# A change to a kernel

A Trainium2 kernel in Tile. Each change is traced through the code before it is run; then its result is given, and at the end why.

## The kernel

This version passes the check below. Parts that the changes do not touch are left out, as marked.

~~~python
from contextlib import ExitStack
import concourse.bass as bass
import concourse.tile as tile
from concourse import mybir
from concourse.masks import make_identity
from concourse._compat import with_exitstack
F32 = mybir.dt.float32
I32 = mybir.dt.int32
U32 = mybir.dt.uint32
AF = mybir.ActivationFunctionType
ALU = mybir.AluOpType
AX = mybir.AxisListType
PSUM = bass.MemoryType.PSUM
DRAM = bass.MemoryType.DRAM
P = 128
GJ = 7
GT = P * GJ
KS = 7
PAD = 3
@with_exitstack
def conv_attn_hybrid_kernel(
    ctx: ExitStack,
# ... lines 23 to 44 left out
):
    nc = tc.nc
    N, C, H, W = x.shape
    HW = H * W
    T = N * HW
    E = Wg.shape[1]
    FF = W1.shape[2]
    NF = FF // P
    CAP = int(1.25 * T / E)
    RW = C + 1 + E
    GR = 16
    NSET = E * (E + 1) // 2
    NONE = -(-(T + NSET * (GR - 1)) // GR) * GR
    ROWS = NONE + GR
    SB = 4
    NH = 8
    HD = C // NH
# ... lines 62 to 64 left out
    NK = N // 2
    NG = T // GT
    GPP = 2 * HW // GT
    TC = T // P
    assert C == P and N % 2 == 0 and (2 * HW) % GT == 0 and CAP % GR == 0 and E == 8
    assert T < 2**24 and ROWS < 2**24
    dram = ctx.enter_context(tc.tile_pool(name="dram", bufs=1, space=DRAM))
    conv_d = dram.tile([N, C, HW], F32, name="conv_d")
    t_d = dram.tile([T, C], F32, name="t_d")
    xb_d = dram.tile([ROWS, RW], F32, name="xb_d")
    t2_d = dram.tile([N, C, HW], F32, name="t2_d")
    mk_d = dram.tile([N, E2, HW], F32, name="mk_d")
    al_d = dram.tile([T], F32, name="al_d")
    fo_d = dram.tile([N, E2, C], F32, name="fo_d")
    band_d = dram.tile([C, KS * 2 * H], F32, name="band_d")
    const = ctx.enter_context(tc.tile_pool(name="const", bufs=1))
    ident = const.tile([P, P], F32, name="ident")
    make_identity(nc, ident)
    ones = const.tile([P, P], F32, name="ones")
    nc.vector.memset(ones, 1.0)
    turn = const.tile([C, C], F32, name="turn")
# ... lines 86 to 92 left out
    most = const.tile([C, 1], F32, name="most")
# ... lines 94 to 98 left out
    eps = const.tile([P, 2], F32, name="eps")
    nc.vector.memset(eps[:, 0:1], 1e-6)
    nc.vector.memset(eps[:, 1:2], 1e-5)
    def group_rows(d, g):
        return d[g * GT : (g + 1) * GT, :].rearrange("(j p) c -> p j c", p=P)
    def over(t, n):
        return t.unsqueeze(2).to_broadcast([t.shape[0], t.shape[1], n])
    def across(t, n):
        return t.unsqueeze(1).to_broadcast([t.shape[0], n, t.shape[1]])
    def segments(gl):
        got, t0 = [], gl * GT
        while t0 < (gl + 1) * GT:
            im = t0 // HW
            n = min((gl + 1) * GT, (im + 1) * HW) - t0
            got.append((im, t0 - im * HW, t0 - gl * GT, n))
            t0 += n
        return got
    def by_tile(t):
        return t.rearrange("c (j p) -> c j p", p=P)
    def inverse(pool, ss, e, name, bufs, r):
        st = pool.tile([P, 3, GJ], F32, name=name, bufs=bufs)
        v, y, a = (st[:, i, :] for i in range(3))
        nc.scalar.activation(v, ss, AF.Identity, bias=eps[:, e : e + 1], scale=1.0 / C)
        nc.scalar.activation(y, v, AF.Ln)
        nc.scalar.activation(y, y, AF.Exp, scale=-0.5)
        yield
        nc.gpsimd.tensor_tensor(a, v, y, ALU.mult)
        nc.gpsimd.tensor_tensor(a, a, y, ALU.mult)
        nc.gpsimd.tensor_scalar(a, a, -0.5, 1.5, ALU.mult, ALU.add)
        nc.gpsimd.tensor_tensor(r, y, a, ALU.mult)
        yield
    class InOrder:
        def __init__(self, engine):
            self.engine, self.last = engine, None
        def __getattr__(self, name):
            def issue(*a, **k):
                r = getattr(self.engine, name)(*a, **k)
                if self.last is not None:
                    tc.add_manual_dep(
                        r.ins, self.last,
                        mybir.DependencyInfo(
                            mybir.DependencyClass.NoSync, mybir.DependencyReason.DATA
                        ),
                        reason="order of the text",
                    )
                self.last = r.ins.name
                return r
            return issue
    def run(steps):
        for _ in steps:
            pass
    def in_turn(works):
        works, going = iter(works), []
        while True:
            new = next(works, None)
            if new is not None:
                going.append(new)
            if not going:
                return
            going = [w for w in going if next(w, run) is not run]
    WP = W + 2 * PAD
    HP = P // 2
    NB = N // 2
    WH, CH = W // 2, C // 2
    NE, NO = (KS + 1) // 2, KS // 2
    BL = (KS - 1) * 2 * H + H
    HH, QP = H // 2, P // 4
    assert H <= HP and N % 2 == 0 and W % 2 == 0 and NB * (WH + 1) * 4 <= 2048
    assert H % 2 == 0 and HH <= QP
    with tc.tile_pool(name="cv_c", bufs=1) as cc, tc.tile_pool(
        name="cv", bufs=3
    ) as cv, tc.tile_pool(name="cv_p", bufs=8, space=PSUM) as cvp:
        wt = cc.tile([C, KS, KS], F32, name="wt")
        nc.sync.dma_start(wt.rearrange("c a b -> c (a b)"), dw_kernel.rearrange("c o a b -> c (o a b)"))
        gp = cc.tile([C, KS, 2 * H], F32, name="gp")
# ... lines 174 to 177 left out
        bias = cc.tile([P, C], F32, name="bias")
        nc.sync.dma_start(bias, dw_bias.partition_broadcast(P))
        nbuf = 3
        bands = [cc.tile([P, KS, 2 * H], F32, name=f"band{i}") for i in range(nbuf)]
        turned_bands = [cc.tile([P, KS + NO, 2, QP], F32, name=f"br{i}") for i in range(nbuf)]
        xins = [cc.tile([P, N, WP], F32, name=f"xin{i}") for i in range(nbuf)]
# ... lines 184 to 188 left out
        def products(c, part):
            bt, xi, xs = turned_bands[c % nbuf], xins[c % nbuf], sums_of_x[c]
            wide = WH + (part == 1)
            pss = [cvp.tile([P, NB, wide], F32, name="cps") for r in range(2)]
# ... lines 193 to 212 left out
        for c in range(CH):
# ... lines 214 to 232 left out
            xs = sums_of_x[c] = cv.tile([P, N, WP // 2], F32, name="xs")
# ... lines 234 to 237 left out
            ot = cv.tile([P, NB, 2, W], F32, name="ot", bufs=3)
            for r in range(2):
                cr = r * CH + c
                ea = cv.tile([P, NB, WH], F32, name="ea", bufs=4)
# ... lines 242 to 263 left out
    RO = C + C + E
    CHUNKS = ((0, 4), (4, GJ))
    chosen = ExitStack()
    ch = chosen.enter_context(tc.tile_pool(name="ch", bufs=1))
    rst = ch.tile([P, TC], F32, name="rst")
    lgs = ch.tile([P, TC, E], F32, name="lgs")
    share = ch.tile([P, TC], F32, name="share")
    negl = ch.tile([P, TC], F32, name="negl")
    kept = ch.tile([P, TC, E], F32, name="kept")
    NQ = 4
    NGR = CAP // GR + E
    NBIG = NGR // P
    NREST = NQ * (NGR - NBIG * P)
    NBLK = NBIG - (-NREST // P)
    assert NREST % 16 == 0
    pi = ch.tile([P, E, NBLK], I32, name="pi")
    code = ch.tile([P, E, E], F32, name="code")
    nc.gpsimd.memset(code, -1.0)
    upper = ch.tile([P, E, E], F32, name="upper")
# ... lines 283 to 288 left out
    base = ch.tile([P, E, E], F32, name="base")
    FQ = GR - 1
    FW = E
    assert FQ * FW <= P
    fill = ch.tile([P, E * E // FW], I32, name="fill")
    lane = ch.tile([P, 2], I32, name="lane")
# ... lines 295 to 297 left out
    lanef = ch.tile([P, 2], F32, name="lanef")
    nc.vector.tensor_copy(lanef, lane)
    count = ch.tile([P, P // E], F32, name="count")
    for i in range(P // E):
        nc.gpsimd.memset(count[:, i : i + 1], float(i))
    own = ch.tile([P, E], F32, name="own")
    nc.vector.tensor_scalar(own, count[:, :E], lanef[:, 0:1], None, ALU.is_equal)
    place = ch.tile([P, P // E], F32, name="place")
    nc.vector.tensor_scalar(place, count, lanef[:, 1:2], None, ALU.is_equal)
    bet = ch.tile([C, 1], F32, name="bet")
    rw = ch.tile([C, RO], F32, name="rw")
    cb = ch.tile([P, C + E], F32, name="cb")
    pairs = ExitStack()
    pa_ = pairs.enter_context(tc.tile_pool(name="pairs", bufs=1))
    HALF = 2.0**23
    key = pa_.tile([P, E, TC], F32, name="key")
    less = pa_.tile([P, 1], F32, name="less")
    nc.vector.memset(less, -HALF)
    first_of = pa_.tile([P, E], F32, name="first_of")
    for e in range(E):
        nc.gpsimd.memset(first_of[:, e : e + 1], float(E - e))
    with tc.tile_pool(name="rt_c", bufs=1) as cc, tc.tile_pool(
        name="rt", bufs=6
    ) as rt, tc.tile_pool(name="rt_p", bufs=8, space=PSUM) as rtp:
# ... lines 322 to 324 left out
        gam = cc.tile([C, 1], F32, name="gam")
        nc.sync.dma_start(gam, ln_gamma.unsqueeze(1))
        nc.sync.dma_start(bet, ln_beta.unsqueeze(1))
        wg = cc.tile([C, E], F32, name="wg")
        nc.sync.dma_start(wg, Wg)
        bgt = cc.tile([P, E], F32, name="bgt")
        nc.sync.dma_start(bgt, bg.partition_broadcast(P))
        jm = cc.tile([C, C], F32, name="jm")
        nc.vector.tensor_scalar(jm, ident, 1.0 / C, None, ALU.subtract)
        raw = cc.tile([C, RO], F32, name="raw")
# ... lines 335 to 337 left out
        ps = rtp.tile([P, RO], F32, name="pa", tag="pc")
# ... lines 339 to 342 left out
        ps = rtp.tile([P, RO], F32, name="pa", tag="pc")
        nc.tensor.matmul(ps, jm, raw, start=True, stop=True)
        nc.vector.tensor_copy(rw, ps)
        CE = C + E
        jl = cc.tile([C, CE], F32, name="jl")
        nc.vector.tensor_copy(jl[:, :C], jm)
        nc.vector.tensor_copy(jl[:, C:], rw[:, C + C :])
        TB, UT = 3, 4 * GJ
        NC_, NU = -(-TC // TB), TC // UT
        assert TB * CE <= 512 and NU * UT == TC
        pe, ve, ac, gp = (InOrder(e) for e in (nc.tensor, nc.vector, nc.scalar, nc.gpsimd))
        ss = cc.tile([P, TC], F32, name="ss")
# ... lines 355 to 357 left out
        def load(g):
            pr, gl = divmod(g, GPP)
            ct = cts[g] = rt.tile([C, GT], F32, name="ct")
            for im, px, col, n in segments(gl):
                nc.sync.dma_start(ct[:, col : col + n], conv_d[2 * pr + im, :, px : px + n])
        def tiles_of(c):
            return range(c * TB, min((c + 1) * TB, TC))
        def centre(c):
            ps = banks[c] = rtp.tile([P, TB, CE], F32, name="pc")
            for i, t in enumerate(tiles_of(c)):
                g, j = divmod(t, GJ)
                pe.matmul(
                    ps[:, i, :], by_tile(cts[g])[:, j, :], jl, start=True, stop=True
                )
        def squares(c):
            ps, ts = banks[c], tiles_of(c)
            if c % 2 == 0 and len(ts) == TB:
                sq = sqs[c] = rt.tile([P, TB, C], F32, name="sqs", bufs=3)
                ac.activation(sq, ps[:, :, :C], AF.Square)
                return
            for i, t in enumerate(ts):
                sq = rt.tile([P, C], F32, name="sq", bufs=2)
                ac.activation(sq, ps[:, i, :C], AF.Square, accum_out=ss[:, t : t + 1])
        def raws(c):
            ps, ts = banks.pop(c), tiles_of(c)
            ve.tensor_copy(lgs[:, ts.start : ts.stop, :], ps[:, : len(ts), C:])
            if c in sqs:
                ve.tensor_reduce(
                    ss[:, ts.start : ts.stop], sqs.pop(c), AX.X, ALU.add
                )
        def cols(u):
            return slice(u * UT, (u + 1) * UT)
        def unit(u, name, shape=None):
            if (u, name) not in per:
                per[u, name] = rt.tile(shape or [P, UT], F32, name=name)
            return per[u, name]
        def inverse_root(u):
            v, y = unit(u, "v"), unit(u, "y")
            ac.activation(v, ss[:, cols(u)], AF.Identity, bias=eps[:, 0:1], scale=1.0 / C)
            ac.activation(y, v, AF.Ln)
            ac.activation(y, y, AF.Exp, scale=-0.5)
        def scaled(u):
            v, y, r, lg = unit(u, "v"), unit(u, "y"), rst[:, cols(u)], lgs[:, cols(u), :]
            gp.tensor_tensor(v, v, y, ALU.mult)
            gp.tensor_tensor(v, v, y, ALU.mult)
            gp.tensor_scalar(v, v, -0.5, 1.5, ALU.mult, ALU.add)
            gp.tensor_tensor(r, y, v, ALU.mult)
            gp.tensor_tensor(lg, lg, over(r, E), ALU.mult)
            gp.tensor_tensor(lg, lg, across(cb[:, C:], UT), ALU.add)
        def same(out, a, b):
            ve.tensor_tensor(out, a, over(b, E), ALU.is_equal)
        def ranked(w):
            gp.tensor_tensor(w, w, across(first_of, UT), ALU.mult)
        def first_marks(u):
            lg = lgs[:, cols(u), :]
            ve.tensor_reduce(unit(u, "m0"), lg, AX.X, ALU.max)
            same(unit(u, "w0", u3), lg, unit(u, "m0"))
        def first_ranks(u):
            ranked(unit(u, "w0"))
        def first_one(u):
            ve.tensor_reduce(unit(u, "i0"), unit(u, "w0"), AX.X, ALU.max)
            same(unit(u, "w0"), unit(u, "w0"), unit(u, "i0"))
        def others(u):
            rest = unit(u, "rest", u3)
            ve.scalar_tensor_tensor(
                rest, unit(u, "w0"), -3.0e38, lgs[:, cols(u), :], ALU.mult, ALU.add
            )
            ve.tensor_reduce(unit(u, "m1"), rest, AX.X, ALU.max)
        def second_marks(u):
            same(unit(u, "rest"), unit(u, "rest"), unit(u, "m1"))
        def second_ranks(u):
            ranked(unit(u, "rest"))
        def second_one(u):
            ve.tensor_reduce(unit(u, "i1"), unit(u, "rest"), AX.X, ALU.max)
            same(unit(u, "rest"), unit(u, "rest"), unit(u, "i1"))
        def both_ones(u):
            gp.tensor_tensor(unit(u, "rest"), unit(u, "rest"), unit(u, "w0"), ALU.add)
            gp.tensor_tensor(unit(u, "m1"), unit(u, "m1"), unit(u, "m0"), ALU.subtract)
        def shares_first(u):
            ac.activation(unit(u, "m1"), unit(u, "m1"), AF.Exp)
            ac.activation(negl[:, cols(u)], unit(u, "m0"), AF.Copy, scale=-1.0)
        def shares(u):
            m, p, sh_ = unit(u, "m1"), unit(u, "i0"), share[:, cols(u)]
            ve.tensor_scalar(m, m, 1.0, None, ALU.add)
            ve.reciprocal(sh_, m)
            ve.tensor_scalar(p, sh_, 0.5, 1.0, ALU.max, ALU.min)
            ve.tensor_scalar(p, p, 2.0 * HALF, None, ALU.mult)
        def keyed(u):
            w = unit(u, "rest")
            gp.tensor_tensor(w, w, over(unit(u, "i0"), E), ALU.mult)
        def key_kept(u):
            ac.activation(
                key[:, :, cols(u)], unit(u, "rest").rearrange("p t e -> p e t"),
                AF.Identity, bias=less,
            )
            for k in [k for k in per if k[0] == u]:
                del per[k]
# ... lines 455 to 476 left out
    with tc.tile_pool(name="sel", bufs=1) as se, tc.tile_pool(
        name="sel2", bufs=2
    ) as s2, tc.tile_pool(name="sel_p", bufs=2, space=PSUM) as sep:
        def total(cnt):
            ps = sep.tile([P, E], F32, name="tot")
            nc.tensor.matmul(ps, ones, cnt, start=True, stop=True)
            return ps
        pe, ve, ac, gp = (InOrder(e) for e in (nc.tensor, nc.vector, nc.scalar, nc.gpsimd))
        EH = E // 4
        thr = se.tile([P, E], F32, name="thr")
        halves = thr.rearrange("p (k h i) -> p h k i", k=2, h=2)
        more = se.tile([P, 2, EH], F32, name="more")
        nc.vector.memset(more[:, 0], 0.0)
        nc.vector.memset(more[:, 1], float(CAP) / P)
        junk = [se.tile([P, TC], F32, name=f"junk{i}") for i in range(2)]
        cut, under, tots = {}, {}, {}
        for h in range(2):
            cut[h] = s2.tile([P, 2, EH], F32, name=f"cut{h}")
            nc.vector.memset(cut[h], 2.0**23 - 0.5)
        def counts(b, h):
            cnt = s2.tile([P, 2, EH], F32, name=f"cnt{h}")
            ps = tots[h] = sep.tile([P, 2, EH], F32, name="tot")
# ... lines 499 to 502 left out
            under[h] = s2.tile([P, 2, EH], F32, name=f"under{h}")
# ... lines 504 to 519 left out
        def taken(b, h):
            up = s2.tile([P, 2, EH], F32, name=f"up{h}")
            ve.tensor_scalar(up, tots.pop(h), float(T - CAP), 2.0 ** (24 - b), ALU.is_le, ALU.mult)
            cut[h] = halves[:, h] if b == 24 else s2.tile([P, 2, EH], F32, name=f"cut{h}")
            gp.tensor_tensor(cut[h], up, under.pop(h), ALU.add)
# ... lines 525 to 528 left out
        later = se.tile([P, P], F32, name="later")
# ... lines 530 to 534 left out
        ones_c = se.tile([P, TC], F32, name="ones_c")
        nc.gpsimd.memset(ones_c, 1.0)
        one = se.tile([P, 1], F32, name="one")
        nc.gpsimd.memset(one, 1.0)
        negt = se.tile([P, E], F32, name="negt")
        nc.vector.tensor_scalar(negt, thr, -1.0, None, ALU.mult)
        ngt = se.tile([P, E], F32, name="ngt")
        eqs = []
        for e in range(E):
            k = key[:, e, :]
            eq = se.tile([P, TC], F32, name=f"eq{e}")
# ... lines 546 to 559 left out
        lack = se.tile([P, E], F32, name="lack")
        nc.vector.tensor_scalar(lack, total(ngt), float(-CAP), None, ALU.add)
        HC = TC // 2
        def ranks(src, add, name):
            pa = sep.tile([P, 2, 512], F32, name="col", bufs=1)
            pb = sep.tile([P, 2, 512], F32, name="aft", bufs=2)
# ... lines 566 to 569 left out
            run_ = s2.tile([P, TC], F32, name="run")
# ... lines 571 to 576 left out
            out = s2.tile([P, TC], F32, name=name)
# ... lines 578 to 587 left out
        S = E * E
        JB = P // E
        assert TC % JB == 0
        ps = sep.tile([P, JB, E], F32, name="gram", tag="tot")
# ... lines 592 to 596 left out
        sized = se.tile([P, JB, E], F32, name="sized")
        nc.vector.tensor_tensor(sized, ps, over(place, E), ALU.mult)
        part = se.tile([P, E], F32, name="part")
        nc.vector.tensor_reduce(part, sized.rearrange("p j e -> p e j"), AX.X, ALU.add)
        spread = se.tile([P, E, E], F32, name="spread")
        nc.vector.tensor_tensor(spread, over(own, E), across(part, E), ALU.mult)
        ps = sep.tile([P, E, E], F32, name="sizes", tag="tot")
        nc.tensor.matmul(ps, ones, spread, start=True, stop=True)
        size = se.tile([P, E, E], F32, name="size")
        nc.vector.tensor_copy(size, ps)
        def diagonal(t):
            return t.rearrange("p a b -> p (a b)")[:, :: E + 1]
        alone = se.tile([P, E], F32, name="alone")
# ... lines 610 to 614 left out
        ni = se.tile([P, E, E], I32, name="ni")
        nc.vector.tensor_scalar(ni, size, float(GR - 1), None, ALU.add)
        nc.vector.tensor_scalar(ni, ni, 4, None, ALU.logical_shift_right)
        num = se.tile([P, E, E], F32, name="num")
        nc.vector.tensor_copy(num, ni)
        gran = se.tile([P, E, E], F32, name="gran")
# ... lines 621 to 624 left out
        allg = se.tile([P, 1], F32, name="allg")
# ... lines 626 to 631 left out
        def either(t, name):
            two = se.tile([P, E, E], F32, name=name)
            nc.vector.tensor_tensor(two, t, t.rearrange("p a b -> p b a"), ALU.add)
            nc.vector.tensor_copy(diagonal(two), diagonal(t))
            return two
        both, lie = either(num, "both"), either(gran, "lie")
        firsts = se.tile([P, E, E + 1], F32, name="firsts")
# ... lines 639 to 642 left out
        steps = se.tile([P, E, E], F32, name="steps")
        nc.vector.tensor_copy(steps[:, :, 0:1], lie[:, :, 0:1])
        nc.vector.tensor_tensor(steps[:, :, 1:], lie[:, :, 1:], lie[:, :, : E - 1], ALU.subtract)
        order = se.tile([P, NBLK], I32, name="order")
        nc.gpsimd.iota(order, pattern=[[P, NBLK]], base=0, channel_multiplier=1)
        part_ = se.tile([P, 2, NBLK - NBIG], I32, name="part_")
# ... lines 649 to 652 left out
        odd = se.tile([P, NBLK - NBIG], F32, name="odd")
        nc.vector.tensor_copy(odd, part_[:, 1])
        nth = se.tile([P, NBLK], F32, name="nth")
# ... lines 656 to 658 left out
        far = se.tile(b4, F32, name="far")
# ... lines 660 to 665 left out
        ptr = se.tile([P, E, NBLK], F32, name="ptr")
        nc.vector.tensor_reduce(ptr, far, AX.X, ALU.add)
        nc.vector.tensor_tensor(ptr, ptr, nthb, ALU.add)
        has = se.tile([P, E, NBLK], F32, name="has")
# ... lines 670 to 679 left out
        def by_fill(t):
            return t.rearrange("p (i r) b -> p i (r b)", i=S // FW).unsqueeze(2).to_broadcast(f4)
        nc.vector.tensor_tensor(size, base, size, ALU.add)
        nc.vector.scalar_tensor_tensor(num, num, float(GR), base, ALU.mult, ALU.add)
        till = se.tile(f4, F32, name="till")
# ... lines 685 to 688 left out
        within = se.tile(f4, F32, name="within")
        nc.vector.tensor_tensor(within, till, by_fill(num), ALU.is_lt)
        nc.vector.tensor_tensor(till, till, within, ALU.mult)
        ps = sep.tile([P, S // FW], F32, name="ends", tag="tot")
# ... lines 693 to 699 left out
    with tc.tile_pool(name="sc_c", bufs=1) as cc, tc.tile_pool(
        name="sc", bufs=4
    ) as sc, tc.tile_pool(name="sc_p", bufs=2, space=PSUM) as scp:
        tok0 = cc.tile([P, GJ], I32, name="tok0")
        nc.gpsimd.iota(tok0, pattern=[[P, GJ]], base=0, channel_multiplier=1)
        tokf = cc.tile([P, GJ], F32, name="tokf")
        nc.vector.tensor_copy(tokf, tok0)
        before = cc.tile([P, P], F32, name="before")
# ... lines 708 to 712 left out
        power = cc.tile([P, E], F32, name="power")
        for e in range(E):
            nc.vector.memset(power[:, e : e + 1], float(2**e))
        nil = cc.tile([P, RW], F32, name="nil")
        nc.vector.memset(nil, 0.0)
        past = cc.tile([P, 1], F32, name="past")
# ... lines 719 to 722 left out
        S = E * E
        so_far = sc.tile([P, GJ + 1, S], F32, name="so_far")
        nc.vector.memset(so_far[:, GJ, :], 0.0)
        nc.vector.tensor_copy(so_far[0:1, GJ, :], base[0:1].rearrange("p a b -> p (a b)"))
        XS = 6
        outs_ = [cc.tile([P, GJ, 2, RW], F32, name=f"xs{i}") for i in range(XS)]
        adds = [cc.tile([P, GJ, 2, C], F32, name=f"add{i}") for i in range(3)]
        for ad in adds:
            nc.vector.tensor_copy(ad[:, :, 0, :], across(cb[:, :C], GJ))
        def to_rows(d, idx, row):
            s = nc.gpsimd.indirect_dma_start(
                out=xb_d,
                out_offset=bass.IndirectOffsetOnAxis(ap=idx, axis=0),
                in_=row,
                in_offset=None,
                bounds_check=ROWS - 1,
                oob_is_err=False,
            )
            if d:
                tc.declare_no_dep(s.ins, group="rows", reason="no two tokens have one row")
            tc.add_to_no_dep_group("rows", s.ins)
# ... lines 744 to 746 left out
        def load(g):
            pr, gl = divmod(g, GPP)
            ct = cts[g] = sc.tile([C, GT], F32, name="ct", bufs=5)
            xg = xgs[g] = sc.tile([C, GT], F32, name="xg", bufs=5)
            for im, px, col, n in segments(gl):
                nc.sync.dma_start(
                    xg[:, col : col + n],
                    x[2 * pr + im].rearrange("c h w -> c (h w)")[:, px : px + n],
                )
                nc.sync.dma_start(ct[:, col : col + n], conv_d[2 * pr + im, :, px : px + n])
        def sets(g):
            nonlocal so_far
            bits = sc.tile(e3, F32, name="bits", bufs=2)
# ... lines 760 to 762 left out
            mask = sc.tile([P, GJ], F32, name="mask", bufs=2)
            ve.tensor_reduce(mask, bits, AX.X, ALU.add)
            of = ofs[g] = sc.tile([P, GJ, S], F32, name="of")
# ... lines 766 to 768 left out
            was, so_far = so_far, sc.tile([P, GJ + 1, S], F32, name="so_far")
# ... lines 770 to 773 left out
        def ranks(g):
            ps = nexts[g] = scp.tile([P, GJ, S], F32, name="ps")
            pe.matmul(ps, before, ofs[g], start=True, stop=False)
            pe.matmul(ps, ones, counts.pop(g)[:, :GJ, :], start=False, stop=True)
        def places(g):
            of = ofs.pop(g)
            ve.tensor_tensor(of, of, nexts.pop(g), ALU.mult)
            at_ = sc.tile([P, GJ], F32, name="at", bufs=2)
            ve.tensor_reduce(at_, of, AX.X, ALU.add)
            rds[g] = sc.tile([P, GJ], I32, name="rd", bufs=8)
            ve.tensor_scalar(rds[g], at_, float(ROWS), None, ALU.add)
        def add_beta(g):
            ac.activation(xgs[g], xgs[g], AF.Identity, bias=bet)
        def turn_x(g):
            xg, ad = xgs.pop(g), adds[g % 3]
            for j0, j1 in CHUNKS:
                ps = scp.tile([P, 4, C], F32, name="px", bufs=3)
                for j in range(j0, j1):
                    pe.matmul(ps[:, j - j0, :], by_tile(xg)[:, j, :], turn, start=True, stop=True)
                ac.copy(ad[:, j0:j1, 1, :], ps[:, : j1 - j0, :])
        def rows(g):
            cols = slice(g * GJ, (g + 1) * GJ)
            xs, ct = outs_[g % XS], cts.pop(g)
            gates = sc.tile(e3, F32, name="gates", bufs=2)
# ... lines 798 to 802 left out
            for j in range(GJ):
                ps = scp.tile([P, 2, C], F32, name="pa", bufs=3)
# ... lines 805 to 814 left out
            ve.tensor_scalar(
                xs[:, :, 0, C].bitcast(I32), tokf, float(g * GT), None, ALU.add
            )
        def send(g):
            rd, xs = rds.pop(g), outs_[g % XS]
            for j in range(GJ):
                to_rows(g or j, rd[:, j : j + 1], xs[:, j, 0, :])
            ac.dma_start(group_rows(t_d, g), xs[:, :, 1, :C])
        for k in range(-1, NG + 4):
            for back, what in (
                (-1, load), (0, sets), (1, ranks), (1, add_beta), (4, send), (3, rows),
                (2, places), (2, turn_x),
            ):
                if 0 <= k - back < NG:
                    what(k - back)
        for i in range(fill.shape[1]):
            to_rows(1, fill[: FQ * FW, i : i + 1], nil[: FQ * FW])
    with tc.tile_pool(name="ex_w", bufs=2) as ew, tc.tile_pool(
        name="ex", bufs=3
    ) as exp, tc.tile_pool(name="ex_p", bufs=2, space=PSUM) as exps:
        lsq = ew.tile([C, C], F32, name="lsq", bufs=1)
        lst = ew.tile([C, 1], F32, name="lst", bufs=1)
        nc.sync.dma_start(lst, layer_scale.rearrange("c a b -> c (a b)"))
        nc.vector.tensor_scalar(lsq, turn, lst, None, ALU.mult)
        def turned(src, dst):
            n = src.shape[1]
            ps = exps.tile([P, NF, P], F32, name="p_w", bufs=1)
            for f in range(n):
                pe.transpose(ps[:, f, :], src[:, f, :], ident)
            sT = ew.tile([C, NF, P], F32, name="wT")
            nc.scalar.copy(sT[:, :n, :], ps[:, :n, :])
            yield
            ps = exps.tile([P, NF, C], F32, name="p_w", bufs=1)
            for f in range(n):
                pe.matmul(ps[:, f, :], sT[:, f, :], lsq, start=True, stop=True)
            nc.scalar.copy(dst, ps[:, :n, :])
            yield
        def gather(e, b):
            rows, n = (P, GR) if b < NBIG else (min(P, NREST - (b - NBIG) * P), GR // NQ)
            xs = exp.tile([P, GR, RW], F32, name="xe", bufs=5)
            gp.indirect_dma_start(
                out=xs[:rows, :n].rearrange("p r c -> p (r c)"),
                out_offset=None,
                in_=xb_d.rearrange("(g r) c -> g (r c)", r=n),
                in_offset=bass.IndirectOffsetOnAxis(ap=pi[:rows, e, b : b + 1], axis=0),
            )
            return xs, rows, n
        AHEAD = 3
        pe, gp = InOrder(nc.tensor), InOrder(nc.gpsimd)
        blocks = [(e, b) for e in range(E) for b in range(NBLK)]
        blocks = blocks[NBIG:NBLK] + blocks[:NBIG] + blocks[NBLK:]
        got, weights = {}, {}
        xTs, hTs = {}, {}
        def fetched(k):
            if k < len(blocks) and k not in got:
                got[k] = gather(*blocks[k])
        def expert(e):
            w1 = ew.tile([C, FF], F32, name="w1")
            nc.sync.dma_start(w1, W1[e])
            w2r = ew.tile([P, NF, C], F32, name="w2r")
            nc.sync.dma_start(w2r, W2[e].rearrange("(f p) c -> p f c", p=P))
            b1t = ew.tile([P, NF], F32, name="b1t")
            with nc.allow_non_contiguous_dma(reason="512 biases"):
                nc.sync.dma_start(b1t, b1[e].rearrange("(f p) -> p f", p=P))
            b2r = ew.tile([P, 1, C], F32, name="b2r")
            nc.sync.dma_start(b2r[:, 0, :], b2[e].partition_broadcast(P))
            weights[e] = [w1, b1t, w2r, b2r]
        def expert_turned(e):
            w1, b1t, w2r, b2r = weights[e]
            w2 = ew.tile([P, NF, C], F32, name="w2")
            b2t = ew.tile([P, 1, C], F32, name="b2t")
            weights[e] = w1, b1t, w2, b2t[:, 0, :]
            yield from turned(w2r, w2)
            yield from turned(b2r, b2t)
        steps = []
        for i, (e, b) in enumerate(blocks):
            n = GR if b < NBIG else GR // NQ
            steps += [(i, e, s0) for s0 in range(0, n, SB)]
        def rows_in(k):
            i, e, s0 = steps[k]
            xa, rows, n = got[i]
            pt = exps.tile([C, SB, P], F32, name="ept")
            for j in range(SB):
                pe.transpose(pt[:, j, :rows], xa[:rows, s0 + j, :C], ident[:rows, :rows])
            xT = xTs[k] = exp.tile([C, SB, P], F32, name="xeT")
            nc.vector.tensor_copy(xT[:, :, :rows], pt[:, :, :rows])
        def hidden(k):
            i, e, s0 = steps[k]
            rows, xT, (w1, b1t) = got[i][1], xTs.pop(k), weights[e][:2]
            hT = hTs[k] = exp.tile([P, NF, SB, P], F32, name="hT")
            for f in range(NF):
                ph = exps.tile([P, SB, P], F32, name="ph", bufs=3)
                pe.matmul(
                    ph[:, :, :rows], w1[:, f * P : (f + 1) * P], xT[:, :, :rows],
                    start=True, stop=True,
                )
                nc.scalar.activation(
                    hT[:, f, :, :rows], ph[:, :, :rows], AF.Gelu, bias=b1t[:, f : f + 1]
                )
        def rows_out(k):
            i, e, s0 = steps[k]
            (xa, rows, n), hT, (w2, b2t) = got[i], hTs.pop(k), weights[e][2:]
            xs = xa[:, s0 : s0 + SB]
            py = exps.tile([P, SB, C], F32, name="py")
            for j in range(SB):
                for f in range(NF):
                    pe.matmul(
                        py[:rows, j, :], hT[:, f, j, :rows], w2[:, f, :],
                        start=(f == 0), stop=(f == NF - 1),
                    )
            ys = exp.tile([P, SB, C], F32, name="ys", bufs=10)
            nc.vector.tensor_tensor(ys[:rows], py[:rows], across(b2t, SB)[:rows], ALU.add)
            nc.vector.tensor_tensor(
                ys[:rows], ys[:rows],
                xs[:rows, :, C + 1 + e : C + 2 + e].to_broadcast([rows, SB, C]), ALU.mult,
            )
            for j in range(SB):
                s = gp.indirect_dma_start(
                    out=t_d,
                    out_offset=bass.IndirectOffsetOnAxis(ap=xs[:rows, j, C : C + 1].bitcast(I32), axis=0),
                    in_=ys[:rows, j, :],
                    in_offset=None,
                    bounds_check=T - 1,
                    oob_is_err=False,
                    compute_op=ALU.add,
                )
                if i % NBLK or s0 or j:
                    tc.declare_no_dep(s.ins, group=f"add{e}", reason="no token comes twice")
                tc.add_to_no_dep_group(f"add{e}", s.ins)
        expert(0)
        run(expert_turned(0))
        turning = iter(())
        for i in range(AHEAD):
            fetched(i)
        for k in range(-2, len(steps)):
            if k >= 0 and steps[k][2] == 0:
                fetched(steps[k][0] + AHEAD)
                if steps[k][0] % NBLK == 0 and steps[k][1] + 1 < E:
                    expert(steps[k][1] + 1)
            if k + 2 < len(steps):
                rows_in(k + 2)
            if 0 <= k + 1 < len(steps):
                hidden(k + 1)
            if k >= 0:
                rows_out(k)
            if k >= 0 and k + 6 < len(steps) and steps[k + 6][1] != steps[k + 5][1]:
                turning = expert_turned(steps[k + 6][1])
            next(turning, None)
    chosen.close()
    keep = ctx.enter_context(tc.tile_pool(name="keep", bufs=1))
    pT = keep.tile([C, E2, N], F32, name="pT")
    NT = NG * GJ
    FAR = -3.0e38
    Q = 4
    NS = E2 // Q
    assert N * Q == P and 2 * NS <= 2 * E2
    largest = ExitStack()
    big = largest.enter_context(tc.tile_pool(name="big", bufs=1))
    fw1s, fw2s = {}, {}
    def fetch(i):
        e = slice(i * Q, (i + 1) * Q)
        fw1s[i] = big.tile([C, Q, FF2], F32, name="fw1", tag="s", bufs=5)
        nc.sync.dma_start(fw1s[i], weight1[e, :C, :].rearrange("e c f -> c e f"))
        fw2s[i] = big.tile([P, Q, NF2, C], F32, name="fw2", tag="ev", bufs=3)
        nc.sync.dma_start(fw2s[i], weight2[e, :FF2, :].rearrange("e (p f) o -> p e f o", f=NF2))
    with tc.tile_pool(name="at_c", bufs=1) as cc, tc.tile_pool(
        name="at", bufs=2
    ) as at, tc.tile_pool(name="at_p", bufs=2, space=PSUM) as atp:
        tc.keep_in_program_order(
            nc.scalar.preload_act_table_set("natural_log_exp_and_others")
        )
        def bank(name):
            return atp.tile([P, 4, P], F32, name=name, tag="tp", bufs=3)
        wr = at.tile([C, 3 * C], F32, name="wr", tag="lg", bufs=1)
        nc.sync.dma_start(wr, w_qkv)
        ps = bank("p_w")[:, :3, :].rearrange("p a c -> p (a c)")
        nc.tensor.matmul(ps, turn, wr, start=True, stop=True)
        wq = cc.tile([C, 3 * C], F32, name="wq")
        nc.vector.tensor_copy(wq, ps)
        nc.sync.dma_start(wq[C - 1 : C, :], b_qkv.partition_broadcast(1))
        nc.vector.tensor_scalar(wq[:, :C], wq[:, :C], float(C) ** -0.5, None, ALU.mult)
        wpr = big.tile([C, C], F32, name="wpr", tag="s", bufs=5)
        nc.sync.dma_start(wpr, w_proj)
        ps = bank("p_w")
        nc.tensor.transpose(ps[:, 0, :], wpr, ident)
        wpT = big.tile([C, C], F32, name="wpT", tag="ev", bufs=3)
        nc.vector.tensor_copy(wpT, ps[:, 0, :])
        ps = bank("p_w")
        nc.tensor.matmul(ps[:, 0, :], wpT, turn, start=True, stop=True)
        wp = cc.tile([C, C], F32, name="wp")
        nc.vector.tensor_scalar(wp, ps[:, 0, :], -1.0, None, ALU.mult)
        bpr = cc.tile([C, 1], F32, name="bpr")
        nc.sync.dma_start(bpr, b_proj.unsqueeze(1))
        gw = at.tile([E2, C], F32, name="gw", tag="pb", bufs=1)
        nc.sync.dma_start(gw, gate_w)
        gb = cc.tile([2 * E2, 1], F32, name="gb")
        for im in range(2):
            nc.sync.dma_start(gb[im * E2 : (im + 1) * E2, :], gate_b.unsqueeze(1))
        ps = bank("p_w")
        nc.tensor.transpose(ps[:, 0, :E2], gw, ident[:E2, :E2])
        gwr = cc.tile([C, E2], F32, name="gwr")
        nc.vector.tensor_copy(gwr, ps[:, 0, :E2])
        ps = bank("p_w")
        nc.tensor.matmul(ps[:, 0, :E2], turn, gwr, start=True, stop=True)
        gwT = cc.tile([C, E2 + 1], F32, name="gwT")
        nc.vector.tensor_scalar(gwT[:, :E2], ps[:, 0, :E2], most, None, ALU.mult)
        nc.vector.tensor_tensor(gwT[:, E2 :], turn[:, C - 1 : C], ident[:, C - 1 : C], ALU.subtract)
        ps = bank("p_w")
        nc.tensor.matmul(ps[:, 0, 0:1], turn, bpr, start=True, stop=True)
        bp = cc.tile([C, 1], F32, name="bp")
        nc.vector.tensor_copy(bp, ps[:, 0, 0:1])
        zTs = [cc.tile([C, GJ, P], F32, name=f"zT{i}") for i in range(2)]
        ls = cc.tile([P, GJ, 2, E2], F32, name="ls")
        nc.vector.memset(ls, 0.0)
        for i in range(2):
            nc.vector.memset(zTs[i], 1.0)
        pe, ve, sc, gp = (InOrder(e) for e in (nc.tensor, nc.vector, nc.scalar, nc.gpsimd))
        def squares(src, ss):
            sq = at.tile([P, C], F32, name="sq", bufs=2)
            sc.activation(sq[:, : C - 1], src[:, : C - 1], AF.Square, accum_out=ss)
        BETWEEN = 4
        sums_of, roots_of = {}, {}
        def sums_at(g, leaves):
            q = g if leaves else g - BETWEEN
            if q not in sums_of:
                sums_of[q] = at.tile([P, 2, GJ], F32, name="ss")
            return sums_of[q][:, 1 if leaves else 0]
        def there(q):
            return slice(0 if q + BETWEEN < NG else 1, 2 if q >= 0 else 1)
        def root_first(q):
            st = roots_of[q] = at.tile([P, 4, 2, GJ], F32, name="st", bufs=12)
            of = there(q)
            v, y = st[:, 0, of], st[:, 1, of]
            sc.activation(
                v, sums_of.pop(q)[:, of], AF.Identity, bias=eps[:, 1:2], scale=1.0 / C
            )
            sc.activation(y, v, AF.Ln)
            sc.activation(y, y, AF.Exp, scale=-0.5)
        def root_step(q):
            st = roots_of.pop(q)
            v, y, a, r = (st[:, i, there(q)] for i in range(4))
            gp.tensor_tensor(a, v, y, ALU.mult)
            gp.tensor_tensor(a, a, y, ALU.mult)
            gp.tensor_scalar(a, a, -0.5, 1.5, ALU.mult, ALU.add)
            gp.tensor_tensor(r, y, a, ALU.mult)
            if q >= 0:
                us[q].append(st[:, 3, 1])
            if q + BETWEEN < NG:
                roots[q + BETWEEN] = st[:, 3, 0]
        sh = [P, HD, NH, HD]
        def heads(t):
            return t.rearrange("p (h i) -> p h i", i=HD)
        def over_queries(t):
            return heads(t).rearrange("p h j -> p j h").unsqueeze(3).to_broadcast(sh)
        def tile_parts(gl):
            got = []
            for im, px, col, n in segments(gl):
                c, end = col, col + n
                while c < end:
                    if c % P == 0 and end - c >= P:
                        k = (end - c) // P
                        got.append((im, c // P, c // P + k, slice(0, P)))
                        c += k * P
                    else:
                        k = min(end, (c // P + 1) * P) - c
                        got.append((im, c // P, c // P + 1, slice(c % P, c % P + k)))
                        c += k
            return got
        trs, zrs, roots, qs_, oTs, t2s, us, lgt = ({} for _ in range(8))
        kvs, pivot, ss_, evs, sms, rs = ({} for _ in range(6))
        def keys(n):
            kv = kvs[n] = atp.tile([P, 2, 2, C], F32, name="kv", bufs=3)
            for i in range(2):
                g, j = divmod(n + i, GJ)
                pe.matmul(
                    kv[:, i].rearrange("p a c -> p (a c)"), zTs[g % 2][:, j, :], wq[:, C:],
                    start=True, stop=True,
                )
        def ends(n):
            kx = kvs[n, "x"] = at.tile([P, 2, 2, NH], F32, name="kx", bufs=2)
            k4 = kvs[n][:, :, 0].rearrange("p n (h i) -> p n h i", i=HD)
            ve.tensor_reduce(kx[:, 0], k4, AX.X, ALU.max)
            ve.tensor_reduce(kx[:, 1], k4, AX.X, ALU.min)
        def pivots(n):
            kx = kvs.pop((n, "x"))
            c = pivot[n] = at.tile([P, 2, C], F32, name="c", bufs=2)
# ... lines 1101 to 1114 left out
        def offsets(n):
            s = ss_[n] = big.tile(sh, F32, name="s", bufs=5)
            kv = kvs[n - n % 2][:, n % 2]
            c = pivot[n - n % 2][:, n % 2]
            ve.tensor_tensor(
                s, over_queries(kv[:, 0]), heads(c).unsqueeze(1).to_broadcast(sh), ALU.subtract
            )
        def scores(n):
            g, j = divmod(n, GJ)
            s3 = ss_[n].rearrange("p j h i -> p j (h i)")
            gp.tensor_tensor(
                s3, s3, qs_[g][:, 1, j].unsqueeze(1).to_broadcast([P, HD, C]), ALU.mult
            )
        def exps(n):
            sc.activation(ss_[n], ss_[n], AF.Exp)
        def values(n):
            ev = evs[n] = big.tile(sh, F32, name="ev", bufs=3)
            kv = kvs[n - n % 2][:, n % 2]
            ve.tensor_tensor(ev, ss_[n], over_queries(kv[:, 1]), ALU.mult)
        def sums(t, out):
            for j in range(HD):
                pe.matmul(
                    out, t[:, j].rearrange("p h i -> p (h i)"), ident,
                    start=(j == 0), stop=(j == HD - 1), is_transpose=True,
                )
        def sums_s(n):
            if n % 2 == 0:
                sms[n] = atp.tile([C, 2, 2, P], F32, name="sm")
            sums(ss_.pop(n), sms[n - n % 2][:, n % 2, 0, :])
        def sums_ev(n):
            sums(evs.pop(n), sms[n - n % 2][:, n % 2, 1, :])
        def inverse_first(n):
            r = rs[n] = at.tile([C, 2, P], F32, name="r")
            sc.activation(r, sms[n][:, :, 0, :], AF.Ln)
            sc.activation(r, r, AF.Exp, scale=-1.0)
        def quotients(n):
# ... lines 1151 to 1155 left out
            for x, y in ((g, j), (g1, j1)):
                if y == 0:
                    oTs[x] = at.tile([C, GJ, P], F32, name="oT")
# ... lines 1159 to 1163 left out
        def load(g):
            tr = trs[g] = at.tile([P, GJ, C], F32, name="tr", bufs=5)
            nc.sync.dma_start(tr, group_rows(t_d, g))
        def head_squares(g, j0, j1):
            ss = sums_at(g, False)
            for j in range(j0, j1):
                squares(trs[g][:, j, :], ss[:, j : j + 1])
        def head_scale(g, j0, j1):
            if j0 == 0:
                zrs[g] = at.tile([P, GJ, C], F32, name="zr", bufs=1)
            for j in range(j0, j1):
                sc.activation(
                    zrs[g][:, j, :], trs[g][:, j, :], AF.Copy, scale=roots[g][:, j : j + 1]
                )
        held = {}
        def head_turn(g, j0, j1):
            ps = held["x", g, j0] = bank("p_x")
            for j in range(j0, j1):
                pe.transpose(ps[:, j - j0, :], zrs[g][:, j, :], ident)
        def head_turned(g, j0, j1):
            ps = held.pop(("x", g, j0))
            sc.copy(zTs[g % 2][: C - 1, j0:j1, :], ps[: C - 1, : j1 - j0, :])
        def head_query(g, j0, j1):
            ps = held["q", g, j0] = bank("p_q")
            for j in range(j0, j1):
                pe.matmul(
                    ps[:, j - j0, :], zTs[g % 2][:, j, :], wq[:, :C], start=True, stop=True
                )
        def head_queries(g, j0, j1):
            if j0 == 0:
                qs_[g] = at.tile([P, 2, GJ, C], F32, name="q")
            ps = held.pop(("q", g, j0))
            sc.copy(qs_[g][:, 1, j0:j1, :], ps[:, : j1 - j0, :])
            above = qs_[g][:, 0, j0:j1, :]
            sc.activation(above, ps[:, : j1 - j0, :], AF.Relu)
            sc.activation(above, above, AF.Sign)
        def tail_sum(g, j0, j1):
            ps = held["t", g, j0] = bank("pp")
            pe.matmul(
                ps[:, : j1 - j0, :], wp, oTs[g][:, j0:j1, :], start=True, stop=False,
                skip_group_check=True,
            )
            for j in range(j0, j1):
                pe.matmul(
                    ps[:, j - j0, :], trs[g][:, j, :], ident, start=False, stop=(j == j1 - 1),
                    is_transpose=True, skip_group_check=True,
                )
        def tail_summed(g, j0, j1):
            pr, gl = divmod(g, GPP)
            if j0 == 0:
                t2s[g] = at.tile([C, GT], F32, name="t2")
            t2, ps = t2s[g], held.pop(("t", g, j0))
            sc.activation(by_tile(t2)[:, j0:j1, :], ps[:, : j1 - j0, :], AF.Identity, bias=bp)
            if j1 == GJ:
                for im, px, col, n in segments(gl):
                    nc.sync.dma_start(t2_d[2 * pr + im, :, px : px + n], t2[:, col : col + n])
        def tail_row(g, j0, j1):
            ps = held["u", g, j0] = bank("p_u")
            for j in range(j0, j1):
                pe.transpose(ps[:, j - j0, :], by_tile(t2s[g])[:, j, :], ident)
        def tail_rows(g, j0, j1):
            if j0 == 0:
                us[g] = [at.tile([P, GJ, C], F32, name="u", bufs=9)]
            u, ss = us[g][0], sums_at(g, True)
            ps = held.pop(("u", g, j0))
            sc.copy(u[:, j0:j1, :], ps[:, : j1 - j0, :])
            for j in range(j0, j1):
                squares(ps[:, j - j0, :], ss[:, j : j + 1])
        def tail_logits(g):
            ps = held["l", g] = atp.tile([P, GJ, E2 + 1], F32, name="p_l", tag="tp", bufs=3)
            for j in range(GJ):
                pe.matmul(
                    ps[:, j, :], by_tile(t2s[g])[:, j, :], gwT, start=True, stop=True
                )
        def tail_scale(g, k0, k1):
            ps, r = held["l", g], us[g][1]
            for im, j0, j1, p in tile_parts(g % GPP):
                for j in range(max(j0, k0), min(j1, k1)):
                    sc.activation(
                        ls[p, j, im, :], ps[p, j, :E2], AF.Copy, scale=r[p, j : j + 1]
                    )
            if k1 == GJ:
                al = held["a", g] = at.tile([P, GJ], F32, name="al", bufs=2)
                sc.copy(al, ps[:, :, E2])
                del held["l", g]
        def tail_turn(g, j0, j1):
            ps = held["g", g, j0] = bank("p_g")
            for j in range(j0, j1):
                pe.transpose(
                    ps[:, j - j0, :], ls[:, j].rearrange("p a e -> p (a e)"), ident
                )
            if j1 == GJ:
                pe.transpose(ps[:GJ, 3, :], held.pop(("a", g)), ident)
        def tail_turned(g, j0, j1):
            pr, gl = divmod(g, GPP)
            if gl == 0 and j0 == 0:
                lgt[pr] = at.tile([2 * E2, HW], F32, name="lg", bufs=1)
# ... lines 1261 to 1270 left out
            if j1 == GJ:
                aT = at.tile([GJ, P], F32, name="aT", bufs=2)
# ... lines 1273 to 1276 left out
        def choose(pr):
            lg = lgt.pop(pr)
            m8 = at.tile([2 * E2, 8], F32, name="fm8")
            ve.max(m8, lg)
            sm = at.tile([2 * E2, 3], F32, name="fsm")
# ... lines 1282 to 1284 left out
            pb = at.tile([2 * E2, HW], F32, name="pb", bufs=1)
# ... lines 1286 to 1310 left out
            for part in parts:
# ... lines 1312 to 1317 left out
                ps = atp.tile([P, E2], F32, name="acc", tag="tp", bufs=3)
# ... lines 1319 to 1330 left out
        def part_turn(pb, part):
            im, gl, j0, j1, p, px = part
            e, pn = slice(im * E2, (im + 1) * E2), p.stop - p.start
            ps = atp.tile([P, GJ, E2], F32, name="cm", tag="tp", bufs=3)
            for j in range(j1 - j0):
                pe.transpose(
                    ps[:pn, j, :], pb[e, px + j * pn : px + (j + 1) * pn], ident[e, e]
                )
            return ps
        def part_turned(pr, ps, part, tag="mT", bufs=1):
            im, gl, j0, j1, p, px = part
            r, nj, pn = us[pr * GPP + gl][1], j1 - j0, p.stop - p.start
            mT = at.tile([P, GJ, E2], F32, name="mT", tag=tag, bufs=bufs)
            if p.start:
                sc.copy(mT[p, :nj], ps[:pn, :nj])
            for j in range(nj):
                sc.activation(
                    mT[p, j], mT[p, j] if p.start else ps[p, j], AF.Copy,
                    scale=r[p, j0 + j : j0 + j + 1],
                )
            return mT
        def part_sum(pr, ps, mT, part, first, last):
            im, gl, j0, j1, p, px = part
            u = us[pr * GPP + gl][0]
            for j in range(j1 - j0):
                pe.matmul(
                    ps, u[p, j0 + j, :], mT[p, j, :], start=first and j == 0,
                    stop=last and j == j1 - j0 - 1,
                )
        def in_turn_parts(pr, pb, parts):
            ahead = part_turn(pb, parts[0])
            for i, part in enumerate(parts):
                im, px = part[0], part[-1]
                if px == 0:
                    ps = atp.tile([P, E2], F32, name="acc", tag="kv", bufs=3)
# ... lines 1366 to 1392 left out
        ROOT = 32
        CHOICE = 50
# ... lines 1395 to 1406 left out
        def group_work(place):
            for what, of in work.pop(place, ()):
                what(*of)
            if place in choices:
                choosing.append(choose(choices.pop(place)))
            if choosing and next(choosing[0], run) is run:
                choosing.pop(0)
        def tile_work(k, back, what, every=1):
            n = k - back
            if 0 <= n < NT and n % every == 0:
                what(n)
# ... lines 1418 to 1436 left out
    with tc.tile_pool(name="f_c", bufs=1) as cc, tc.tile_pool(
        name="f", bufs=2
    ) as fp, tc.tile_pool(name="f_p", bufs=1, space=PSUM) as fps, tc.tile_pool(
        name="o", bufs=2
    ) as op:
        hb = cc.tile([P, NF2, E2], F32, name="hb")
        rows = cc.tile([E2, FF2], F32, name="hbr")
        nc.sync.dma_start(rows, weight1[:, C, :])
        ps = fps.tile([P, NF2, E2], F32, name="p_hb", tag="p_t", bufs=2)
# ... lines 1446 to 1448 left out
        ob = cc.tile([P, NS, C], F32, name="ob")
# ... lines 1450 to 1454 left out
        outF = cc.tile([E2 + 1, N, C], F32, name="outF")
        nc.vector.memset(outF[E2 : E2 + 1, :, : C - 1], -root / (1.0 - root))
        nc.vector.memset(outF[E2 : E2 + 1, :, C - 1 :], 1.0)
        back = cc.tile([C, C], F32, name="back")
        nc.vector.tensor_scalar(back, turn, most, None, ALU.mult)
        pTb = cc.tile([C, E2, N], F32, name="pTb")
        EB = 512 // N
        for i in range(0, E2, EB):
            ps = fps.tile([P, EB, N], F32, name="p_b", tag="p_t", bufs=2)
            nc.tensor.matmul(ps, back, pT[:, i : i + EB, :], start=True, stop=True)
            nc.vector.tensor_copy(pTb[:, i : i + EB, :], ps)
        so = cc.tile([P, NS, C], F32, name="so")
        for i in range(NS):
# ... lines 1468 to 1470 left out
            ph = fps.tile([P, FF2], F32, name="p_fh", bufs=2)
# ... lines 1472 to 1476 left out
            h = fp.tile([P, FF2], F32, name="fh")
            nc.scalar.copy(h, ph)
            pt = fps.tile([P, NF2, P], F32, name="p_ft", tag="p_t", bufs=2)
            for f in range(NF2):
                nc.tensor.transpose(pt[:, f, :], h[:, f::NF2], ident)
            hT = fp.tile([P, NF2, P], F32, name="fhT")
# ... lines 1483 to 1489 left out
            po = fps.tile([P, C], F32, name="p_fo", bufs=1)
# ... lines 1491 to 1505 left out
        OC = 448
        for n in range(N):
            mk = op.tile([E2 + 1, HW], F32, name="mk")
            nc.sync.dma_start(mk[:E2], mk_d[n])
            nc.sync.dma_start(mk[E2 : E2 + 1], al_d[n * HW : (n + 1) * HW].unsqueeze(0))
            t2 = op.tile([C, HW], F32, name="to")
            nc.sync.dma_start(t2, t2_d[n])
            ot = op.tile([C, HW], F32, name="oo", bufs=2)
            for c0 in range(0, HW, OC):
                ps = fps.tile([C, OC], F32, name="p_o", bufs=3)
# ... lines 1516 to 1519 left out
_INS = [
# ... lines 1521 to 1525 left out
def kernel(**inputs):
# ... lines 1527 to 1533 left out
    for name in _INS:
        a = _np.ascontiguousarray(inputs[name])
        arrays[f"in_{name}_dram"] = a
        args.append(nc.dram_tensor(f"in_{name}_dram", a.shape, _mybir.dt.from_np(a.dtype), kind="ExternalInput").ap())
    shape = arrays["in_x_dram"].shape
    args.append(nc.dram_tensor("out_0_dram", shape, _mybir.dt.float32, kind="ExternalOutput").ap())
# ... lines 1540 to 1544 left out
~~~

## The check

Each version is built for the chip and then run in the instruction-level simulator with its race detector on. The run must end, and the outputs must be finite and agree with the reference within bounds. A version can fail by a data race, a semaphore race, a deadlock, NaN or inf, wrong values, a read of memory that it has not written, or a refusal by the build. The simulator fills memory that was never written with NaN and refuses most reads of bytes that still belong to an earlier tile. Tile gives a tile its slot at its first write; tiles of one tag take their slots in the order in which the code first writes them, while other ready work may be reordered; a deadlock over slots is found when the kernel is built.

## Change 1, to the kernel above

~~~diff
--- before.py
+++ after.py
@@ -942,8 +942,7 @@
                     tc.declare_no_dep(s.ins, group=f"add{e}", reason="no token comes twice")
                 tc.add_to_no_dep_group(f"add{e}", s.ins)
         expert(0)
-        run(expert_turned(0))
-        turning = iter(())
+        turning = expert_turned(0)
         for i in range(AHEAD):
             fetched(i)
         for k in range(-2, len(steps)):
~~~

### Trace

1. The diff has one hunk. `run(expert_turned(0))` is removed, and `turning = iter(())` becomes `turning = expert_turned(0)`. The turning of expert 0's weights no longer runs whole before the loop; it advances by `next(turning, None)` once per trip of `k`. Touched: `weights[0]`, the SBUF tags `w2`, `b2t`, `wT` (pool `ew`, 2 slots), `w2r`, `b2r`, the PSUM tag `p_w` (`bufs=1`), and the order of TensorE instructions through `pe = InOrder(nc.tensor)`. No shape, semaphore or space total changes.

2. The generator's pieces. A generator body starts only at the first `next`.
- Next 1: allocates `w2`, `b2t`, sets `weights[e] = w1, b1t, w2, b2t[:, 0, :]`, then `turned(w2r, w2)` emits NF transposes and `nc.scalar.copy(sT[:, :n, :], ...)`, and yields.
- Next 2: NF matmuls against `lsq`, `nc.scalar.copy(dst, ...)` writes `w2`, yields.
- Next 3: `turned(b2r, b2t)` with n = 1, transpose and copy into a new `wT`, yields.
- Next 4: one matmul, `nc.scalar.copy(dst, ...)` writes `b2t`, yields.
- Next 5: exhausted, returns None.

3. The loop by hand; `next(turning, None)` is the last line of each trip.
- k = -2: `rows_in(0)`; next 1.
- k = -1: `rows_in(1)`, `hidden(0)`; next 2, `w2` written.
- k = 0: `fetched(3)`, `expert(1)`, `rows_in(2)`, `hidden(1)`, `rows_out(0)`; next 3.
- - k = 1: `fetched(4)`, `rows_in(3)`, `hidden(2)`, `rows_out(1)`; next 4, `b2t` written.
- k = 2: `rows_out(2)` is the first to follow the write of `b2t`.

4. Does `hidden(0)` at k = -1 get the right operands? It takes `weights[e][:2]`, which is `w1, b1t` both in the list from `expert` and in the tuple from `expert_turned`. Both are loaded by the DMAs of `expert(0)`, which stands before the loop. Closed.

5. Could `rows_out(0)` pick up the raw `w2r, b2r`? It takes `weights[e][2:]` at k = 0. The reassignment ran in next 1 at k = -2, two trips earlier, so it gets `w2` and `b2t[:, 0, :]`. The shapes suit `across(b2t, SB)`, and the build has no operand to refuse here.

6. Is `w2` written before its first read? The matmuls `pe.matmul(py[:rows, j, :], hT[:, f, j, :rows], w2[:, f, :], ...)` are traced at k = 0; the copy into `w2[:, :4, :]` was traced at the end of k = -1. Write precedes read in the text, so Tile records the dependency.

7. Is `b2t` written before its first read? The read is `nc.vector.tensor_tensor(ys[:rows], py[:rows], across(b2t, SB)[:rows], ALU.add)` in `rows_out(0)`, at k = 0. The only writer under that name is the `nc.scalar.copy(dst, ps[:, :n, :])` of next 4, at the end of k = 1. Between the `ew.tile([P, 1, C], F32, name="b2t")` of next 1 and that read, nothing writes the tile. `blocks` begins with `blocks[NBIG:NBLK]` and then `blocks[:NBIG]`, all of expert 0, so `steps[0]` and `steps[1]` both have e = 0. `rows_out(0)` and `rows_out(1)` therefore both read `b2t` ahead of its write in the text. Dependencies follow the traced order: the later copy becomes a write after these reads, not their producer. The bytes read were never written as `b2t`, on every schedule.

8. Why the later experts are safe. `turning = expert_turned(steps[k + 6][1])` is set when step k+6 is the expert's first; nexts 1 to 4 fall at the ends of k to k+3, and the first `rows_out` is at k+6. Expert 0 has only two trips of lead (k = -2, -1) for four pieces.

9. Is the generator replaced before it ends? Replacement needs `steps[k + 6][1] != steps[k + 5][1]` at k = 0 or 1, so expert 0 would need 6 or 7 steps. A big block gives GR/SB = 4 steps, a rest block 1. The input shapes are not printed, so NBIG is not fixed here; with NBIG at 2 or more there are over 8 steps. In either case the read of step 7 comes first, at k = 0, before the replacement test of that trip.

10. Slots and banks. PSUM holds `p_w` 1, `ept` 2, `ph` 3, `py` 2, which is 8 banks as before. Each `p_w` tile is emptied by its ScalarE copy inside the same piece, before the yield, so the next `p_w` waits only on earlier text. `expert(1)` at k = 0 takes the second slots of `w2r` and `b2r` while `b2r` of expert 0 is still live until next 3: two live tiles in two slots. No cycle forms among these tags.

11. Weighing. The one fault is the read of `b2t` at k = 0 and k = 1 before any write; it is certain. How the builder treats a tile that is read before it has a slot is not printed, and the Trainium skill does not say; a refusal at build is possible but rests on unknown behaviour. The address lies in SBUF that closed pools used earlier, so the bytes either belong to an earlier tile or were never written. The read itself is met before any NaN could travel through `ys` into `t_d`. The forecast is a failure at that read of unwritten memory.

Verdict before the run: it reads memory that it has not written, or goes out of bounds (chance of passing: 2 in 100).

### Result

The version read memory that it had not written, or went out of bounds.

~~~text
RuntimeError: Attempt to read data for sbuf tensor b2t_23349 (id: 2448) accessed memory that's potentially conflicting with
  - key_7968 (line 313, id: 297)
  - xs1_12822 (line 728, id: 1421)
~~~

## Trying a fix

Step 7 found it: the refused read of `b2t_23349` is `rows_out(0)` taking the unwritten `b2t`, on bytes last held by `key_7968` or `xs1_12822`. The two negative trips must supply all four pieces; two per trip does so and keeps the turning inside the loop.

~~~diff
--- before.py
+++ after.py
@@ -960,4 +960,6 @@
                 turning = expert_turned(steps[k + 6][1])
             next(turning, None)
+            if k < 0:
+                next(turning, None)
     chosen.close()
     keep = ctx.enter_context(tc.tile_pool(name="keep", bufs=1))
~~~

Pieces 1 and 2 now fall at k = -2, pieces 3 and 4 at k = -1, so both `w2` and `b2t` are written before `rows_out(0)` at k = 0. Later experts still advance once per trip. PSUM stays at 8 banks and `wT` needs two slots. The remaining risk is the new TensorE order, with `rows_in(0)` ahead of the first turning; none of the gathers traced before the loop waits on that turning, so no cycle is seen. A pass is expected. Chance of passing: 93 in 100.

The patched version passed the check.

The pass confirms that four pieces traced at k = -2 and -1 put the write of `b2t` ahead of `rows_out(0)`; the patched version was not run on a chip. The patch cures the fault and gives up only the pace of one piece per trip for expert 0. "The two negative trips must supply all four pieces" is too strong: two `next(turning, None)` calls before the loop would also leave two pieces for those trips. That `wT` "needs two slots" is too strong as well: it has two, but piece 3 writes the second `wT` only after the matmuls of piece 2 have last read the first, so one slot would serve.

## Why change 1 failed

The rule comes from the message and from the check's description: the simulator refuses most reads of a tile while its bytes still belong to earlier tiles, and it refused this one. The traced order decides which access comes first, and a write traced later cannot supply an earlier read. In the original kernel `run(expert_turned(0))` wrote `b2t` before the loop.

A chip would give wrong values too (not run): `rows_out(0)` and `rows_out(1)` would add stale bytes as expert 0's bias, multiply by the gate and accumulate the result into `t_d`.

The trace in hindsight. Steps 3 and 7 decided it, and both hold. Step 6 took NF as 4 without a printed shape for `W1`, with only "512 biases" to support it, and step 9 left NBIG open. Its "over 8 steps" also takes a rest block for granted: two big blocks alone give exactly 8, which is still more than the 6 or 7 that would matter. None of this bears on the fault. The result settles both doubts of step 11: the build did not refuse a read before the first write, and the bytes belonged to earlier tiles rather than being untouched. The patched version passed, and no second fault showed.

To carry over. When a generator that was run whole is instead advanced by one `next` per loop trip, count the `next` calls up to each tile's write and compare that trip with the trip of the tile's first read; within one trip the order of the lines decides. The same check serves for any write that a change moves later in the traced order, with or without a generator. Check the first item apart, since its lead can be shorter than that of the later ones.
